# A change to a kernel

A Trainium2 kernel in raw Bass. Each change is traced through the code before it is run; then its result is given, and at the end why.

## The inputs

From the reference program:

~~~python
kernel_name = 'mk_gnn_ffn_d2_gnn_r8_5fb8da'
~~~

The reference program's inputs, by name, type and shape:

~~~text
x: float32 [6250, 256]
src: int32 [100000]
dst: int32 [100000]
L0_gnn_weight: float32 [256, 256]
L0_gnn_attn_l: float32 [4, 64]
L0_gnn_attn_r: float32 [4, 64]
L0_ffn_router_w1: float32 [256, 128]
L0_ffn_router_b1: float32 [128]
L0_ffn_router_w2: float32 [128, 6]
L0_ffn_router_b2: float32 [6]
L0_ffn_expert_w1: float32 [6, 256, 256]
L0_ffn_expert_b1: float32 [6, 256]
L0_ffn_expert_w2: float32 [6, 256, 256]
L0_ffn_expert_b2: float32 [6, 256]
L0_ffn_expert_w3: float32 [6, 256, 256]
L0_ffn_expert_b3: float32 [6, 256]
L1_gnn_W: float32 [256, 256]
L1_gnn_att_src: float32 [4, 64]
L1_gnn_att_dst: float32 [4, 64]
L1_gnn_bias: float32 [256]
L1_ffn_Wg: float32 [256, 8]
L1_ffn_bg: float32 [8]
L1_ffn_W1: float32 [8, 256, 1024]
L1_ffn_b1: float32 [8, 1024]
L1_ffn_W2: float32 [8, 1024, 256]
L1_ffn_b2: float32 [8, 256]
~~~

## The kernel

This version passes the check below. Parts that the changes do not touch are left out, as marked.

~~~python
import concourse.bass as bass
from concourse import mybir
from contextlib import ExitStack
F32 = mybir.dt.float32
I32 = mybir.dt.int32
F32R = mybir.dt.float32r
BF16 = mybir.dt.bfloat16
ALU = mybir.AluOpType
ACT = mybir.ActivationFunctionType
AX = mybir.AxisListType
P = 128
NODES, DIM = 6250, 256
EDGES = 100000
HEADS, CH = 4, 64
TILES = -(-NODES // P)
TAIL = NODES - (TILES - 1) * P
BODY = 7
TRIPS = TILES // BODY
assert TRIPS * BODY == TILES
KC = DIM // P
EPS = 1e-5
MT = 256
# ... lines 23 to 26 left out
NODEROWS = TILES * P
MAXT = -(-NODES // MT)
CAP = (MAXT + 1) * MT
NT = (2 * NODES) // MT + E1 + 2
# ... lines 31 to 34 left out
OFFS = (0, 6 * P, 12 * P)
# ... lines 36 to 49 left out
def freed(eng, sem, n):
    eng.wait_ge(sem, n + 1)
class Chain:
    def __init__(self, eng, sem, base=0):
        self.eng, self.sem, self.base, self.n = eng, sem, base, 0
    def mark(self, ins):
        self.n += 1
        ins.then_inc(self.sem, 1)
    def settle(self):
        self.eng.wait_ge(self.sem, self.base + self.n)
    def link(self, ins):
        self.mark(ins)
        self.settle()
def gnn_moe(nc, out, x, src, dst, L0_gnn_weight, L0_gnn_attn_l, L0_gnn_attn_r, L0_ffn_router_w1, L0_ffn_router_b1, L0_ffn_router_w2, L0_ffn_router_b2, L0_ffn_expert_w1, L0_ffn_expert_b1, L0_ffn_expert_w2, L0_ffn_expert_b2, L0_ffn_expert_w3, L0_ffn_expert_b3, L1_gnn_W, L1_gnn_att_src, L1_gnn_att_dst, L1_gnn_bias, L1_ffn_Wg, L1_ffn_bg, L1_ffn_W1, L1_ffn_b1, L1_ffn_W2, L1_ffn_b2, upto=99):
    with ExitStack() as whole:
        K = Shared()
        K.nc = nc
# ... lines 67 to 72 left out
            def sem(name, indirect=False):
                if indirect:
                    return whole.enter_context(nc.semaphore(f"{tag}_{name}"))
                used.append(stack.enter_context(nc.semaphore(f"{tag}_{name}")))
                return used[-1]
# ... lines 78 to 85 left out
        K.tools = tools
        sb, pb, sem = tools(whole, "g")
        def dram(name, shape, dt=F32):
            return nc.dram_tensor(name, shape, dt, kind="Internal").ap()
        K.T0 = dram("xt_ar", [TILES * P, DIM + 4])
        K.AL = dram("al", [TILES * P, 4])
        K.T1 = dram("h_as", [TILES * P, DIM + 4])
        K.XS = dram("slot_rows", [DUMP + 2 * P, WIDE])
        K.YS = dram("expert_out", [YDUMP + (max(E0, E1) + 1) * MT, DIM])
        K.SRCP = dram("src_padded", [EDGES + SE], I32)
        K.DSTP = dram("dst_padded", [EDGES + SE])
        K.GR = dram("granule_range", [2, NGRAN])
        K.RT = dram("tile_range", [TILES, 2])
        K.X = sb("x", [P, TILES, DIM])
        K.ident = sb("ident", [P, P])
        K.iota = sb("iota", [P, 512])
        K.pid = sb("pid", [P, 1])
        K.valid = sb("valid", [P, 1])
        K.valids = sb("valids", [P, TILES, 1])
        K.dump = sb("dump", [P, TILES, 2])
        K.vneg = sb("vneg", [P, 1])
        K.eps = sb("eps", [P, 1])
        K.tri = sb("tri", [P, P], BF16)
        K.ones = sb("ones", [P, P], BF16)
        K.onesf = sb("onesf", [P, max(TILES, NT)])
        K.POS = sb("slot_of", [P, TILES, 2], I32)
        K.WT = sb("weight_of", [P, TILES, 2])
        K.TE = sb("slot_tiles", [P, NT, 6], I32)
        K.PADS = sb("pads", [P, E1], I32)
        K.LAST = sb("last_pair", [P, 1], I32)
        K.ET = sb("edge_steps", [1, TILES, 3], I32)
        K.AD = sb("as_ad", [P, TILES, 8])
        K.dstI = sb("dst_first", [P, TILES], I32)
        K.srcI = sb("src_first", [P, TILES], I32)
# ... lines 120 to 135 left out
def setup(K, x, src, dst):
    nc = K.nc
    with ExitStack() as stack:
        sb, pb, sem = K.tools(stack, "s")
# ... lines 140 to 151 left out
        with nc.Block() as block:
            @block.gpsimd
            def _(gp):
# ... lines 155 to 157 left out
                nc.gpsimd.memset(K.ident[:, :], 0.0).then_inc(made, 1)
                nc.gpsimd.memset(K.ones[:, :], 1.0).then_inc(made, 1)
# ... lines 160 to 206 left out
            def _(act):
                act.dma_start(K.SRCP[0:EDGES].rearrange("(p e) -> p e", p=EROWS),
                              src.rearrange("(p e) -> p e", p=EROWS)).then_inc(stored, 16)
# ... lines 210 to 212 left out
                for k in range(2):
                    a = k * NODEROWS + NODES
                    act.dma_start(K.YS[a:(k + 1) * NODEROWS, :], zero[0:NODEROWS - NODES, :]).then_inc(stored, 16)
# ... lines 216 to 221 left out
def edge_ranges(K):
    nc = K.nc
    with ExitStack() as stack:
        sb, pb, sem = K.tools(stack, "er")
# ... lines 226 to 229 left out
        last = sb("last", [TILES, 1])
# ... lines 231 to 240 left out
        with nc.Block() as block:
# ... lines 242 to 255 left out
            def _(v):
                ch = Chain(v, step)
# ... lines 258 to 260 left out
                ch.link(nc.vector.tensor_scalar(last[:, :], first[:, :], float(P - 1), None, ALU.add))
                ch.link(nc.vector.tensor_scalar(hi[:, :], hi[:, :], first[:, 0:1], None, ALU.is_ge))
                ch.link(nc.vector.scalar_tensor_tensor(hi[:, :], lo[:, :], last[:, 0:1], hi[:, :], ALU.is_le, ALU.mult))
# ... lines 264 to 273 left out
                assert ch.n == 13
# ... lines 275 to 279 left out
def project(K, tag, pre, gat_weights=None, router=None, gate=None):
    nc = K.nc
    with ExitStack() as stack:
        sb, pb, sem = K.tools(stack, tag)
        routed = not gat_weights
        NC = DIM + 8 if gat_weights else (E0 if router else E1)
        stats = sb("stats", [P, BODY, 6])
        mv = sb("mv", [P, BODY, 2])
        std = sb("std", [P, BODY, 1])
        rstd = sb("rstd", [P, BODY, 1])
        yg = sb("yg", [P, BODY, DIM])
        yT = sb("yT", [P, BODY, KC, P])
        og = sb("og", [P, BODY, NC])
        w = sb("w", [P, KC, R0 if router else NC])
        if gat_weights:
            att = sb("att", [P, 2, DIM])
            prod = sb("prod", [P, 2, DIM])
        else:
            bias = sb("bias", [P, NC])
            E = NC
            Y = sb("Y", [P, TILES, WIDE])
            token = sb("token", [P, TILES])
            lg = sb("lg", [P, BODY, E])
# ... lines 303 to 308 left out
            Mb = sb("Mb", [P, BODY, E], BF16)
            before = sb("before", [P, E], BF16)
# ... lines 311 to 313 left out
            pr = pb("pr", [P, 512])
        if router:
            w2 = sb("w2", [P, NC])
            rb1 = sb("rb1", [P, 1])
            rhT = sb("rhT", [P, BODY, P])
            pR = [pb(f"pR{n}", [P, 512]) for n in range(2)]
        if pre == "attn0":
            rows = sb("rows", [P, BODY, DIM + 4])
            left = sb("left", [P, BODY, 4])
# ... lines 323 to 326 left out
        if pre == "combine":
            rows = sb("rows", [P, 2, BODY, DIM])
        pT = [pb(f"pT{n}", [P, 512]) for n in range(2)]
        pO = [pb(f"pO{n}", [P, 512]) for n in range(2)]
        w_in = sem("w_in")
        w_ready = sem("w_ready")
# ... lines 333 to 338 stand in the diff
        stats_ready = sem("stats_ready")
        std_ready = sem("std_ready")
        y_ready = sem("y_ready")
        y_kept = sem("y_kept")
        pT_ready = sem("pT_ready")
        yT_ready = sem("yT_ready")
        pR_ready = sem("pR_ready")
        rh_ready = sem("rh_ready")
        pO_ready = sem("pO_ready")
        o_ready = sem("o_ready")
# ... lines 349 to 355 left out
        masks = sem("masks")
        ranks = sem("ranks")
        slots_ready = sem("slots_ready")
        moved = sem("moved")
        sent = [sem(f"sent{k}", indirect=True) for k in range(2)] if routed else None
        count_in = sem("count_in")
        lifts = (rows_used, o_ready, pT_ready, y_kept, pO_ready, yT_ready, rh_ready, og_free)
        if routed:
# ... lines 364 to 376 left out
        def tables(ch):
            V = nc.vector
            v = ch.eng
            WT = K.WT
            v.sem_inc(count_in, 1)
            V.tensor_tensor(WT[:, :, 1:2], WT[:, :, 1:2], WT[:, :, 0:1], ALU.subtract).then_inc(exp_in, 1)
            ch.mark(V.tensor_scalar(kt[:, :], K.iota[:, 0:MAXT], float(MT), None, ALU.mult))
            ch.mark(V.tensor_scalar(tj[:, :], K.iota[:, 0:NT], float(MT), None, ALU.mult))
            v.wait_ge(ranks, TRIPS + 1)
            ch.link(V.tensor_copy(cnt[:, :], pr[:, 0:E]))
            ch.mark(V.tensor_tensor(K.PADS[:, 0:E], cnt[:, :], region[:, :], ALU.add))
            ch.link(V.tensor_tensor(cmp[:, :, :], cnt[:, :].rearrange("p (e o) -> p e o", o=1).to_broadcast([P, E, MAXT]),
                                    kt[:, :].rearrange("p (o k) -> p o k", o=1).to_broadcast([P, E, MAXT]), ALU.is_gt))
            ch.link(V.tensor_reduce(nt[:, :].rearrange("p (e o) -> p e o", o=1), cmp[:, :, :], AX.X, ALU.add))
            ch.mark(V.tensor_scalar(skip[:, :], nt[:, :], -float(MT), float(CAP), ALU.mult, ALU.add))
            ch.link(V.tensor_tensor_scan(end[:, :], K.onesf[:, 0:E], nt[:, :], 0.0, ALU.mult, ALU.add))
            ch.mark(V.tensor_scalar(c2[:, 1:NT], K.iota[:, 1:NT], 2.0, end[:, E - 1:E], ALU.mult, ALU.is_lt))
            ch.mark(V.tensor_scalar(ended[:, :], end[:, :], end[:, E - 1:E], None, ALU.is_lt))
            ch.link(V.tensor_tensor(cj[:, :, :], end[:, :].rearrange("p (o e) -> p o e", o=1).to_broadcast([P, NT, E]),
                                    K.iota[:, 0:NT].rearrange("p (j o) -> p j o", o=1).to_broadcast([P, NT, E]), ALU.is_le))
            ch.mark(V.tensor_reduce(half[:, :], c2[:, 1:NT], AX.X, ALU.add))
            ch.mark(V.tensor_reduce(final[:, :], ended[:, :], AX.X, ALU.add))
            ch.link(V.tensor_reduce(te[:, :, 0:1], cj[:, :, :], AX.X, ALU.add))
            ch.mark(V.tensor_copy(K.LAST[:, :], half[:, :]))
            ch.link(V.tensor_tensor(cj[:, :, :], cj[:, :, :], skip[:, :].rearrange("p (o e) -> p o e", o=1).to_broadcast([P, NT, E]), ALU.mult))
            ch.mark(V.tensor_scalar(te[:, :, 0], te[:, :, 0], final[:, 0:1], None, ALU.min))
            ch.link(V.tensor_reduce(te[:, :, 1:2], cj[:, :, :], AX.X, ALU.add))
            ch.link(V.tensor_tensor(te[:, :, 1], te[:, :, 1], tj[:, :], ALU.add))
            ch.mark(V.tensor_scalar(te[:, :, 1], te[:, :, 1], float(E * CAP), None, ALU.min))
            for n, at in ((2, 2), (1, 4)):
                ch.mark(V.memset(te[:, 0:n, at:at + 1], 1.0))
                ch.mark(V.tensor_tensor(te[:, n:NT, at], te[:, n:NT, 0], te[:, 0:NT - n, 0], ALU.not_equal))
            ch.settle()
            for at, less in ((2, -1.0), (4, 0.0)):
                ch.mark(V.tensor_tensor_scan(te[:, :, at + 1], K.onesf[:, 0:NT], te[:, :, at], less, ALU.mult, ALU.add))
            ch.settle()
            ch.mark(V.tensor_copy(K.TE[:, :, :], te[:, :, :]))
            v.wait_ge(exp_out, TRIPS + 1 if router else 1)
            ch.link(V.tensor_scalar(WT[:, :, 0:1], WT[:, :, 1:2], 1.0, None, ALU.add))
            ch.link(V.reciprocal(WT[:, :, 0:1], WT[:, :, 0:1]))
            ch.mark(V.tensor_tensor(WT[:, :, 1:2], WT[:, :, 1:2], WT[:, :, 0:1], ALU.mult))
# ... lines 418 to 429 stand in the diff
            @block.sync
            def _(sp):
                if gat_weights:
                    wd, first, second = gat_weights
                    for k in range(KC):
                        sp.dma_start(w[:, k, 0:DIM], wd[k * P:(k + 1) * P, :]).then_inc(w_in, 16)
                    for n, a in enumerate((first, second)):
                        sp.dma_start(att[:, n, :], a.rearrange("h c -> (h c)").partition_broadcast(P)).then_inc(w_in, 16)
                elif router:
                    r1, b1, r2, b2 = router
                    sp.dma_start(w[:, :, :], r1.rearrange("(k p) n -> p k n", p=P)).then_inc(w_in, 16)
                    sp.dma_start(rb1[:, :], b1.rearrange("(p o) -> p o", o=1)).then_inc(w_in, 16)
                    sp.dma_start(w2[:, :], r2).then_inc(w_in, 16)
                    sp.dma_start(bias[:, :], b2.partition_broadcast(P)).then_inc(w_in, 16)
                else:
                    wg, bg = gate
                    sp.dma_start(w[:, :, :], wg.rearrange("(k p) n -> p k n", p=P)).then_inc(w_in, 16)
                    sp.dma_start(bias[:, :], bg.partition_broadcast(P)).then_inc(w_in, 16)
# ... lines 448 to 458 stand in the diff
                            sp.dma_start(K.T0[bass.ds(r0, BODY * P), :].rearrange("(t p) c -> p t c", p=P),
                                         og[:, :, 0:DIM + 4]).then_inc(stored, 16)
                            sp.dma_start(K.AL[bass.ds(r0, BODY * P), :].rearrange("(t p) c -> p t c", p=P),
                                         og[:, :, DIM + 4:DIM + 8]).then_inc(stored, 16)
                        else:
                            sp.dma_start(K.T1[bass.ds(r0, BODY * P), :].rearrange("(t p) c -> p t c", p=P),
# ... lines 465 to 468 left out
            def _(gp):
                lift(gp, lifts)
                if routed:
                    nc.gpsimd.iota(token[:, :], pattern=[[P, TILES]], base=0, channel_multiplier=1,
                                   allow_small_or_imprecise_dtypes=True).then_inc(token_made, 1)
                def gather(i):
                    for j in range(BODY):
                        t = i * BODY + j
                        freed(gp, rows_used, max(0, t - BODY + 1))
                        gp.indirect_dma_start(rows[:, j, :], None, K.T0,
                                              bass.IndirectOffsetOnAxis(ap=K.dstI[:, t:t + 1], axis=0)).then_inc(gathered[j], 16)
                        gp.indirect_dma_start(left[:, j, :], None, K.AL,
                                              bass.IndirectOffsetOnAxis(ap=K.srcI[:, t:t + 1], axis=0)).then_inc(gathered[j], 16)
                def scatter(i, k):
                    gp.wait_ge(slots_ready, i + 1)
                    freed(gp, y_kept, (i + 1) * BODY)
                    if k == 1:
                        gp.wait_ge(moved, i + 1)
# ... lines 487 to 494 stand in the diff
                        scatter(i - late, 0)
                    if routed and 0 <= i - late - 1 < TRIPS:
                        scatter(i - late - 1, 1)
                if routed:
                    for k in range(2):
                        gp.wait_ge(sent[k], 16 * TILES)
            @block.vector
            def _(v):
                if gat_weights:
                    ch = Chain(v, w_ready)
                    v.wait_ge(w_in, 16 * n_w)
                    for k in range(KC):
                        ch.link(nc.vector.tensor_tensor(prod[:, :, :], att[:, :, :],
                                                        w[:, k:k + 1, 0:DIM].to_broadcast([P, 2, DIM]), ALU.mult))
                        ch.link(nc.vector.tensor_reduce(w[:, k, DIM:DIM + 8],
                                                        prod[:, :, :].rearrange("p n (h c) -> p (n h) c", h=HEADS),
                                                        AX.X, ALU.add))
                if routed:
                    v.wait_ge(token_made, 1)
                    nc.vector.tensor_copy(Y[:, :, DIM], token[:, :]).then_inc(consts, 1)
                    nc.vector.tensor_scalar(rev[:, :], K.iota[:, 0:E], -1.0, float(E), ALU.mult, ALU.add).then_inc(consts, 1)
# ... lines 516 to 523 stand in the diff
                            v.wait_ge(gathered[j], i * 32 + 32)
                        ch.link(nc.vector.tensor_tensor(z[:, :, :], left[:, :, :], rows[:, :, DIM:DIM + 4], ALU.add))
                        ch.link(nc.vector.scalar_tensor_tensor(z[:, :, :], z[:, :, :], 0.01, z[:, :, :], ALU.mult, ALU.max))
                        ch.link(nc.vector.tensor_reduce(z1[:, :, :], z[:, :, :], AX.X, ALU.max))
                        nc.vector.tensor_tensor(z[:, :, :], z[:, :, :], z1[:, :, :].to_broadcast([P, BODY, 4]),
                                                ALU.subtract).then_inc(z_ready, 1)
                        v.wait_ge(exps_done, i + 1)
                        ch.link(nc.vector.tensor_reduce(z1[:, :, :], z[:, :, :], AX.X, ALU.add))
                        ch.link(nc.vector.reciprocal(z1[:, :, :], z1[:, :, :]))
                        ch.link(nc.vector.tensor_tensor(z[:, :, :], z[:, :, :], z1[:, :, :].to_broadcast([P, BODY, 4]), ALU.mult))
                        for j in range(BODY):
                            ch.mark(nc.vector.tensor_tensor(
                                mix[:, j, :].rearrange("p (h c) -> p h c", h=HEADS),
                                rows[:, j, 0:DIM].rearrange("p (h c) -> p h c", h=HEADS),
                                z[:, j, :].rearrange("p (h o) -> p h o", o=1).to_broadcast([P, HEADS, CH]), ALU.mult))
# ... lines 539 to 544 left out
                        for j in range(BODY):
                            Xt = K.X[:, tiles(t0 + j, 1), :].rearrange("p o (h c) -> p (o h) c", h=HEADS)
                            nc.vector.tensor_tensor(Xt, Xt, tmp[:, j:j + 1, :].to_broadcast([P, HEADS, CH]),
# ... lines 548 to 550 left out
                    if pre == "combine":
                        v.wait_ge(rows_in, i * 32 + 32)
                        for j in range(BODY):
                            Xt = K.X[:, tiles(t0 + j, 1), :].rearrange("p o d -> p (o d)")
                            Wt = K.WT[:, tiles(t0 + j, 1), :].rearrange("p o d -> p (o d)")
                            ch.mark(nc.vector.scalar_tensor_tensor(Xt, rows[:, 0, j, :], Wt[:, 0:1], Xt, ALU.mult, ALU.add))
                        ch.settle()
                        for j in range(BODY):
                            Xt = K.X[:, tiles(t0 + j, 1), :].rearrange("p o d -> p (o d)")
                            Wt = K.WT[:, tiles(t0 + j, 1), :].rearrange("p o d -> p (o d)")
                            nc.vector.scalar_tensor_tensor(Xt, rows[:, 1, j, :], Wt[:, 1:2], Xt,
                                                           ALU.mult, ALU.add).then_inc(rows_used, 1)
                        freed(v, rows_used, i * BODY + BODY)
                        v.sem_inc(gate_sem, 1)
                    for j in range(BODY):
                        ch.mark(nc.vector.bn_stats(stats[:, j, :], K.X[:, tiles(t0 + j, 1), :].rearrange("p o d -> p (o d)")))
                    ch.settle()
                    v.sem_inc(gate_sem, 1)
# ... lines 569 to 593 stand in the diff
                    val = lg
                    if router:
                        ch.link(V.tensor_reduce(r[:, :, :], lg[:, :, :], AX.X, ALU.max))
                        V.tensor_tensor(p[:, :, :], lg[:, :, :], r[:, :, :].to_broadcast(te), ALU.subtract).then_inc(exp_in, 1)
                        v.wait_ge(exp_out, i + 1)
                        ch.link(V.tensor_reduce(r[:, :, :], p[:, :, :], AX.X, ALU.add))
                        ch.link(V.reciprocal(r[:, :, :], r[:, :, :]))
                        ch.link(V.tensor_tensor(p[:, :, :], p[:, :, :], r[:, :, :].to_broadcast(te), ALU.mult))
                        val = p
                    for k in range(2):
                        top = K.WT[:, tiles(t0, BODY), k:k + 1]
                        ch.link(V.tensor_reduce(top, val[:, :, :], AX.X, ALU.max))
                        ch.link(V.tensor_tensor(c[0][:, :, :], val[:, :, :], top.to_broadcast(te), ALU.is_equal))
                        ch.link(V.tensor_tensor(c[0][:, :, :], c[0][:, :, :], of_expert(rev), ALU.mult))
                        ch.link(V.tensor_reduce(r[:, :, :], c[0][:, :, :], AX.X, ALU.max))
                        ch.link(V.tensor_tensor(M[k][:, :, :], c[0][:, :, :], r[:, :, :].to_broadcast(te), ALU.is_equal))
                        if k == 0:
                            ch.link(V.scalar_tensor_tensor(val[:, :, :], M[0][:, :, :], -HUGE, val[:, :, :], ALU.mult, ALU.add))
                    for k in range(2):
                        ch.mark(V.tensor_tensor(M[k][:, :, :], M[k][:, :, :], K.valids[:, tiles(t0, BODY), :].to_broadcast(te), ALU.mult))
                    ch.settle()
                    V.tensor_tensor(Mb[:, :, :], M[0][:, :, :], M[1][:, :, :], ALU.add).then_inc(masks, 1)
                    v.wait_ge(ranks, i + 1)
                    ch.link(V.tensor_tensor(rank[:, :, :], pr[:, 0:BODY * E].rearrange("p (t e) -> p t e", e=E), of_expert(region), ALU.add))
                    ch.mark(V.tensor_reduce(here[:, :].rearrange("p (e o) -> p e o", o=1), Mb[:, :, :].rearrange("p t e -> p e t"), AX.X, ALU.add))
                    for k in range(2):
                        ch.mark(V.tensor_tensor(c[k][:, :, :], M[k][:, :, :], rank[:, :, :], ALU.mult))
                    ch.settle()
                    ch.mark(V.tensor_tensor(before[:, :], before[:, :], here[:, :], ALU.add))
                    for k in range(2):
# ... lines 624 to 651 stand in the diff
                            if j == 0:
                                freed(act, og_free, i)
                            if tag != "a0":
                                nc.scalar.activation(K.AD[:, bass.ds(t0 + j, 1), :].rearrange("p o d -> p (o d)"),
                                                     pO[j % 2][:, DIM:DIM + 8], ACT.Copy)
                            nc.scalar.activation(og[:, j, :], pO[j % 2][:, 0:NC], ACT.Copy).then_inc(o_ready, 1)
# ... lines 658 to 664 stand in the diff
                                             ACT.Copy).then_inc(yT_ready, 1)
                        if not gat_weights:
                            nc.scalar.activation(Y[:, bass.ds(t0 + j, 1), 0:DIM].rearrange("p o d -> p (o d)"), yg[:, j, :],
                                                 ACT.Copy).then_inc(y_kept, 1)
# ... lines 669 to 731 stand in the diff
def experts(K, tag, E, wa, ba, H, func, wm, bm, wl, bl):
    nc = K.nc
    HC = H // P
    units = HC + (H // P if wm is not None else 0)
    with ExitStack() as stack:
        sb, pb, sem = K.tools(stack, tag)
# ... lines 738 to 740 left out
        WA = [parts(f"WA{b}", [P, KC, H]) for b in range(2)]
        WL = [parts(f"WL{b}", [P, HC, DIM]) for b in range(2)]
        WM = [parts(f"WM{b}", [P, HC, H]) for b in range(2)] if wm is not None else None
        rawA = sb("rawA", [P, KC, H])
# ... lines 745 to 747 left out
        BA = sb("BA", [P, E * HC])
        BM = sb("BM", [P, E * HC]) if wm is not None else None
# ... lines 750 to 754 left out
        xT = parts("xT", [P, KC, MT])
# ... lines 756 to 759 left out
        pX = [pb(f"pX{b}", [P, KC, MT]) for b in range(2)]
        pH = [pb(f"pH{n}", [P, 512]) for n in range(4)]
        pO = [pb(f"pO{n}", [P, 512]) for n in range(2)]
# ... lines 763 to 783 left out
        o_ready = sem("o_ready")
# ... lines 785 to 787 left out
        lifts = (xT_ready, to_ready, pH_ready, h_ready, wa_split, wm_split, wl_split, o_ready, *pX_ready, *tile_done, *ob_free) + ((l_ready,) if parted else ())
        n_b = 2 if wm is not None else 1
        def field(eng, j, c, top):
            at = slice(j, j + 1) if isinstance(j, int) else bass.ds(j, 1)
            return eng.value_load(K.TE[0:1, at, c:c + 1].rearrange("o a b -> o (a b)"), min_val=0, max_val=top)
        def last_pair(eng):
            return eng.value_load(K.LAST[0:1, 0:1], min_val=0, max_val=(NT - 1) // 2 - 1)
        with nc.Block() as block:
            @block.gpsimd
            def _(gp):
# ... lines 798 to 800 left out
                def split_last(i, b):
                    before = field(gp, i * 2 + b, 3, NT)
# ... lines 803 to 810 left out
                    gp.wait_ge(wl_high, before + 1)
# ... lines 812 to 814 left out
                with gp.Fori(0, gp.snap(last_pair(gp) + 1)) as i:
                    for b in range(2):
                        freed(gp, o_ready, (i * 2 + b + 1) * SUB)
# ... lines 818 to 828 left out
            def _(sp):
# ... lines 830 to 836 left out
                def load(to, in_sem, src, row, rows):
                    sp.dma_start(to[:, :, :], src[bass.ds(row, rows), :].rearrange("(k p) h -> p k h", p=P)).then_inc(in_sem, 16)
                def rows(i, b):
# ... lines 840 to 843 left out
                    sp.dma_start(xs[b][:, :, :], K.XS[bass.ds(r0, MT), :].rearrange("(s p) d -> p s d", p=P)).then_inc(x_in[b], 16)
                def weights(i, b):
                    e = field(sp, i * 2 + b, 0, E - 1)
                    before = field(sp, i * 2 + b, 3, NT)
                    ra = sp.snap(e * DIM)
                    rl = sp.snap(e * H)
                    with sp.If(field(sp, i * 2 + b, 4, 1) > 0):
# ... lines 851 to 857 left out
                        sp.dma_start(rawB[:, :], bl_r[bass.ds(ra, DIM)].partition_broadcast(P)).then_inc(wl_in, 16)
                sp.wait_ge(pad_made, 2)
                for e in range(E):
                    r0 = sp.value_load(K.PADS[0:1, e:e + 1], min_val=0, max_val=BLANK - MT)
                    sp.dma_start(K.XS[bass.ds(r0, MT), :].rearrange("(s p) d -> p s d", p=P), pad[:, e % 2, :, :]).then_inc(padded, 16)
                sp.dma_start(K.XS[E * CAP:E * CAP + MT, :].rearrange("(s p) d -> p s d", p=P), pad[:, E % 2, :, :]).then_inc(padded, 16)
                sp.wait_ge(padded, 16 * (E + 1))
                last = last_pair(sp)
# ... lines 866 to 874 left out
            def _(pe):
                def transpose(i, b):
                    pe.wait_ge(x_in[b], i * 16 + 16)
                    if not isinstance(i, int):
                        freed(pe, xT_ready, i * 2 + b - 1)
                    for s in range(SUB):
                        for k in range(KC):
                            last = nc.tensor.transpose(pX[b][:, k, s * P:(s + 1) * P], xs[b][:, s, k * P:(k + 1) * P], K.ident[:, :])
                    last.then_inc(pX_ready[b], 1)
# ... lines 884 to 889 left out
                def hidden(i, b, W, src, nk, u0):
                    for u in range(HC):
                        if u0 + u - 3 > HC or not u0:
                            freed(pe, h_ready, (i * 2 + b) * units + max(0, u0 + u - 3))
                        for k in range(nk):
                            last = product(pH[(u0 + u) % 4][:, 0:MT], [w[:, k, u * P:(u + 1) * P] for w in W[b]],
                                           [a[:, k, :] for a in src], k == 0, k == nk - 1)
                        last.then_inc(pH_ready, 1)
# ... lines 898 to 908 left out
                def final(i, b):
# ... lines 910 to 912 left out
                    for s in range(SUB):
                        freed(pe, o_ready, (i * 2 + b) * SUB)
                        for k in range(HC):
                            last = product(pO[s][:, 0:DIM], [a[:, k, s * P:(s + 1) * P] for a in act_in[b]],
                                           [w[:, k, :] for w in WL[b]], k == 0, k == HC - 1)
                        last.then_inc(half_ready if s == 0 else tile_done[b], 1)
                pe.wait_ge(biases_in, 16 * n_b)
                last = last_pair(pe)
# ... lines 921 to 940 left out
            def _(act):
                act.wait_ge(biases_in, 16 * n_b)
                with act.Fori(0, act.snap(last_pair(act) + 1)) as i:
                    for b in range(2):
                        e = field(act, i * 2 + b, 0, E - 1)
                        freed(act, tile_done[b], i)
                        for u in range(units):
                            freed(act, pH_ready, (i * 2 + b) * units + u + 1)
                            dst, bias, c = (hT, BA, u) if u < HC else (mT, BM, u - HC)
                            at = bias[:, bass.ds(e * HC + c, 1)]
# ... lines 951 to 953 left out
                            nc.scalar.activation(dst[b][0][:, c, :], pH[u % 4][:, 0:MT], func, bias=at).then_inc(h_ready, 1)
            @block.vector
            def _(v):
# ... lines 957 to 966 left out
                def split_others(i, b, u, before):
# ... lines 968 to 973 left out
                    at = slice(u * size, (u + 1) * size)
                    V.tensor_copy(high[:, at], raw[:, at]).then_inc(wa_high, 1)
                    def rest():
                        v.wait_ge(wa_high, before * HC + (u + 1))
# ... lines 978 to 981 left out
                def low(i, b, following):
                    i2, b2 = (i, 1) if b == 0 else (i + 1, 0)
                    if following:
                        before = field(v, i2 * 2 + b2, 3, NT)
# ... lines 986 to 1010 left out
                def o_out(i, b):
# ... lines 1012 to 1014 left out
                    for s in range(SUB):
# ... lines 1016 to 1019 left out
                        V.tensor_tensor(ob[b][:, s, :], pO[s][:, 0:DIM], BL[b][:, :], ALU.add).then_inc(o_ready, 1)
                for e in range(2):
                    last = V.memset(pad[:, e, :, 0:DIM], 0.0)
                last.then_inc(pad_made, 1)
                last = last_pair(v)
# ... lines 1025 to 1043 left out
def attention(K, bias_in):
    nc = K.nc
    J = range(len(CHUNKS))
    with ExitStack() as stack:
        sb, pb, sem = K.tools(stack, "at")
# ... lines 1049 to 1056 left out
        with nc.Block() as block:
# ... lines 1058 to 1075 left out
            def _(gp):
                gp.wait_ge(gm_ready, 1)
                nc.gpsimd.partition_all_reduce(gt[:, :], gm[:, :], P, bass.bass_isa.ReduceOp.max).then_inc(gm_all, 1)
# ... lines 1079 to 1085 left out
        G = [sb(f"G{j}", [P, CHUNKS[j], DIM + 4]) for j in J]
        OH = [sb(f"OH{j}", [P, CHUNKS[j], P]) for j in J]
        OT = [sb(f"OT{j}", [P, CHUNKS[j], P]) for j in J]
# ... lines 1089 to 1094 left out
        bias = sb("bias", [P, DIM])
# ... lines 1096 to 1114 left out
        chain = sem("chain")
# ... lines 1116 to 1119 left out
        def tile_steps(eng, t):
            at = slice(t, t + 1) if isinstance(t, int) else bass.ds(t, 1)
# ... lines 1122 to 1124 left out
        with nc.Block() as block:
            @block.sync
            def _(sp):
                sp.dma_start(bias[:, :], bias_in.partition_broadcast(P)).then_inc(bias_ld, 16)
                with sp.Fori(0, TILES) as t:
# ... lines 1130 to 1133 left out
                    sp.dma_start(own[:, :], K.T1[bass.ds(r0, P), :]).then_inc(own_in, 16)
                    with sp.Fori(0, n) as g:
# ... lines 1136 to 1138 left out
                        at = [sp.snap(e0 + OFFS[j]) for j in J]
                        for j in J:
                            ne = CHUNKS[j] * P
                            freed(sp, scored[j], s)
                            sp.dma_start(idx[j][:, :], K.SRCP[bass.ds(at[j], ne)].rearrange("(p c) -> p c", p=P)).then_inc(src_in[j], 16)
                            freed(sp, onehots[j], s)
                            sp.dma_start(dcol[j][:, :], K.DSTP[bass.ds(at[j], ne)].rearrange("(p c) -> p c", p=P)).then_inc(dst_in[j], 16)
                            sp.dma_start(drow[j][:, :], K.DSTP[bass.ds(at[j], ne)].partition_broadcast(P)).then_inc(dst_in[j], 16)
            @block.gpsimd
            def _(gp):
                lift(gp, lifts)
                n, s0 = tile_steps(gp, TILES - 1)
                with gp.Fori(0, gp.snap(s0 + n)) as s:
                    for j in J:
# ... lines 1153 to 1155 left out
                        for c in range(CHUNKS[j]):
                            gp.indirect_dma_start(G[j][:, c, :], None, K.T1,
                                                  bass.IndirectOffsetOnAxis(ap=idx[j][:, c:c + 1], axis=0)).then_inc(gathered[j], 16)
            @block.vector
            def _(v):
# ... lines 1161 to 1178 left out
                def weigh(s, j):
                    c = CHUNKS[j]
                    v.wait_ge(ex_ready, s * NJ + j + 1)
                    rows = G[j][:, :, 0:DIM].rearrange("p c (h k) -> p c h k", h=HEADS)
                    ex = G[j][:, :, DIM:DIM + 4].rearrange("p c (h o) -> p c h o", o=1).to_broadcast([P, c, HEADS, CH])
                    V.tensor_tensor(rows, rows, ex, ALU.mult).then_inc(msg_ready, 1)
# ... lines 1185 to 1208 left out
                def tile(t, before):
# ... lines 1210 to 1213 left out
                    V.tensor_copy(cur[:, :], adm[:, bass.ds(t, 1), :].rearrange("p o k -> p (o k)")).then_inc(cur_ready, 1)
# ... lines 1215 to 1221 left out
                    V.tensor_tensor(ACC[:, 0:DIM].rearrange("p (h k) -> p h k", h=HEADS),
                                    own[:, 0:DIM].rearrange("p (h k) -> p h k", h=HEADS),
                                    ex_t.rearrange("p (h o) -> p h o", o=1).to_broadcast([P, HEADS, CH]), ALU.mult).then_inc(own_used, 1)
# ... lines 1225 to 1256 left out
            def _(pe):
                def destinations(s, j):
                    freed(pe, onehots[j], s + 1)
                    freed(pe, scored[j], s)
                    for c in range(CHUNKS[j]):
                        last = nc.tensor.matmul(pAd[j][:, 8 * c:8 * c + 8], OT[j][:, c, :], cur[:, :], start=True, stop=True)
                    last.then_inc(ad_ready, 1)
                def aggregate(s, j):
                    pe.wait_ge(msg_ready, s * NJ + j + 1)
                    for c in range(CHUNKS[j]):
                        last = nc.tensor.matmul(pAgg[:, 0:DIM + 4], OH[j][:, c, :], G[j][:, c, :],
                                                start=(j == 0 and c == 0), stop=(j == NJ - 1 and c == CHUNKS[j] - 1))
                    last.then_inc(agg_done[j], 1)
# ... lines 1270 to 1282 left out
def finish(K, out, combine):
    nc = K.nc
    with ExitStack() as stack:
        sb, pb, sem = K.tools(stack, "f")
        rows = [sb(f"rows{k}", [P, BODY, DIM]) for k in range(4)]
        rows_in = [sem(f"rows_in{b}") for b in range(2)]
# ... lines 1289 to 1291 left out
        with nc.Block() as block:
            @block.scalar
            def _(act):
                for i in range(TRIPS if combine else 0):
# ... lines 1296 to 1298 left out
                    for k in range(2):
                        a = k * NODEROWS + i * BODY * P
                        act.dma_start(rows[2 * b + k][:, :, :],
                                      K.YS[a:a + BODY * P, :].rearrange("(t p) d -> p t d", p=P)).then_inc(rows_in[b], 16)
            @block.vector
            def _(v):
                for i in range(TRIPS if combine else 0):
                    b = i % 2
                    v.wait_ge(rows_in[b], 32 * (i // 2 + 1))
# ... lines 1308 to 1315 left out
            def _(sp):
# ... lines 1317 to 1322 left out
                sp.wait_ge(stored, 16 * (TRIPS + 1))
# ... lines 1324 to 1342 left out
~~~

## The check

Each version is built for the chip and then run in the instruction-level simulator with its race detector on. The run must end, and the outputs must be finite and agree with the reference within bounds. A version can fail by a data race, a semaphore race, a deadlock, NaN or inf, wrong values, a read of memory that it has not written, or a refusal by the build. The simulator fills memory that was never written with NaN and refuses most reads of bytes that still belong to an earlier tile. The race detector takes semaphore waits and drains, with what follows from them, as order. Queue order serves between TensorE's matmuls and transposes, except in the row-tile case below; on another engine it does not order a compute instruction's write after an earlier compute instruction's read, whatever the distance. It also counts as data races, when nothing orders them, two engines on one PSUM bank and 32-partition quadrant, reads included; two matmuls from different row tiles of one tiling mode into one bank and quadrant; and two Pool instructions in which different Q7 cores both read or both write the same 16 partitions, the cores being counted from each operand's start partition. A wait on an engine's compute instruction covers its earlier compute instructions. Most reads of SBUF or PSUM bytes last written under another tensor's name are refused, padding included.

## Change 1, to the kernel above

~~~diff
--- before.py
+++ after.py
@@ -333,6 +333,8 @@
         gathered = [sem(f"gathered{j}", indirect=True) for j in range(BODY)] if pre == "attn0" else None
         rows_in = sem("rows_in")
         rows_used = sem("rows_used")
+        rstd_ready = sem("rstd_ready")
+        place_chain = sem("place_chain")
         chain = sem("chain")
         exps_done = sem("exps_done")
         z_ready = sem("z_ready")
@@ -418,12 +420,11 @@
         n_w = 4 if gat_weights else (4 if router else 2)
         n_tables = (3 if tag == "a0" else 1) if gat_weights else 0
         def load_results(sp, i):
-            at = [sp.snap(i * (BODY * P) + k * NODEROWS) for k in range(2)] if not isinstance(i, int) else [k * NODEROWS for k in range(2)]
             freed(sp, rows_used, i * BODY)
             for k in range(2):
-                a = at[k] if not isinstance(i, int) else at[k]
-                src = K.YS[bass.ds(a, BODY * P), :] if not isinstance(i, int) else K.YS[a:a + BODY * P, :]
-                sp.dma_start(rows[:, k, :, :], src.rearrange("(t p) d -> p t d", p=P)).then_inc(rows_in, 16)
+                a = i * (BODY * P) + k * NODEROWS
+                at = slice(a, a + BODY * P) if isinstance(i, int) else bass.ds(sp.snap(a), BODY * P)
+                sp.dma_start(rows[:, k, :, :], K.YS[at, :].rearrange("(t p) d -> p t d", p=P)).then_inc(rows_in, 16)
         def tiles(t, n):
             return slice(t, t + n) if isinstance(t, int) else bass.ds(t, n)
         with nc.Block() as block:
@@ -448,11 +449,12 @@
                 if gat_weights:
                     if pre == "combine":
                         load_results(sp, 0)
+                        load_results(sp, 1)
                     with sp.Fori(0, TRIPS) as i:
                         r0 = sp.snap(i * (BODY * P))
                         if pre == "combine":
-                            with sp.If(i < TRIPS - 1):
-                                load_results(sp, i + 1)
+                            with sp.If(i < TRIPS - 2):
+                                load_results(sp, i + 2)
                         n_st = sp.snap((i + 1) * (32 if tag == "a0" else 16))
                         freed(sp, o_ready, i * BODY + BODY)
                         if tag == "a0":
@@ -487,8 +489,8 @@
                     for t in range(i * BODY, (i + 1) * BODY):
                         gp.indirect_dma_start(K.XS, bass.IndirectOffsetOnAxis(ap=K.POS[:, t, k:k + 1], axis=0),
                                               Y[:, t, :], None).then_inc(sent[k], 16)
-                late = 1 if pre == "attn0" else 0
-                for i in range(TRIPS + 2):
+                late = 2 if pre == "attn0" else 0
+                for i in range(TRIPS + late + 1):
                     if pre == "attn0" and i < TRIPS:
                         gather(i)
                     if routed and 0 <= i - late < TRIPS:
@@ -516,8 +518,9 @@
                     nc.vector.tensor_scalar(region[:, :], K.iota[:, 0:E], float(CAP), None, ALU.mult).then_inc(consts, 1)
                     nc.vector.memset(before[:, :], 0.0).then_inc(consts, 1)
                     v.wait_ge(consts, 4)
-                def trip(i, per):
+                def update(i):
                     t0 = i * BODY
+                    per = {None: 0, "attn0": 6 + 2 * BODY, "combine": BODY}[pre] + BODY
                     ch = Chain(v, chain, i * per)
                     if pre == "attn0":
                         for j in range(BODY):
@@ -569,25 +572,27 @@
                     for j in range(BODY):
                         last = nc.vector.bn_aggr(mv[:, j, :], stats[:, j, :])
                     last.then_inc(stats_ready, 1)
+                    assert ch.n == per
+                def norm(i):
+                    t0 = i * BODY
                     v.wait_ge(std_ready, i + 1)
-                    ch.link(nc.vector.reciprocal(rstd[:, :, :], std[:, :, :]))
+                    nc.vector.reciprocal(rstd[:, :, :], std[:, :, :]).then_inc(rstd_ready, 1)
+                    v.wait_ge(rstd_ready, i + 1)
                     freed(v, pT_ready, i * BODY)
-                    if not gat_weights:
+                    if routed:
                         freed(v, y_kept, i * BODY)
                     for j in range(BODY):
                         nc.vector.tensor_scalar(yg[:, j, :], K.X[:, tiles(t0 + j, 1), :].rearrange("p o d -> p (o d)"),
                                                 mv[:, j, 0:1], rstd[:, j, :], ALU.subtract, ALU.mult).then_inc(y_ready, 1)
-                    if not gat_weights:
-                        for j in range(BODY):
-                            freed(v, pO_ready, i * BODY + j + 1)
-                            nc.vector.tensor_tensor(lg[:, j, :],
-                                                    pO[j % 2][:, 0:NC], bias[:, :], ALU.add).then_inc(o_ready, 1)
-                    if routed:
-                        freed(v, o_ready, (i + 1) * BODY)
-                        place(ch, i, t0)
-                    return ch.n
-                def place(ch, i, t0):
+                placing = 21 + (4 if router else 0)
+                def place(i):
                     V = nc.vector
+                    t0 = i * BODY
+                    ch = Chain(v, place_chain, i * placing)
+                    freed(v, pO_ready, i + 1)
+                    V.tensor_tensor(lg[:, :, :], pO[0][:, 0:BODY * E].rearrange("p (t e) -> p t e", e=E),
+                                    bias[:, :].rearrange("p (o e) -> p o e", o=1).to_broadcast([P, BODY, E]), ALU.add).then_inc(o_ready, 1)
+                    freed(v, o_ready, i + 1)
                     te = [P, BODY, E]
                     def of_expert(ap):
                         return ap[:, :].rearrange("p (o e) -> p o e", o=1).to_broadcast(te)
@@ -624,28 +629,43 @@
                         ch.mark(V.tensor_reduce(pos[:, :, k:k + 1], c[k][:, :, :], AX.X, ALU.add))
                     ch.settle()
                     ch.link(V.tensor_tensor(pos[:, :, :], pos[:, :, :], K.dump[:, tiles(t0, BODY), :], ALU.add))
-                    if not isinstance(i, int):
+                    assert ch.n == placing, ch.n
+                    if not isinstance(i, int) or i > 0:
                         move(i - 1, t0 - BODY)
                     V.tensor_copy(K.POS[:, tiles(t0, BODY), :], pos[:, :, :]).then_inc(slots_ready, 1)
                 def move(i, t0):
                     v.wait_ge(sent[0], i * (16 * BODY) + 16 * BODY)
                     nc.vector.tensor_scalar(Y[:, tiles(t0, BODY), DIM:DIM + 1].rearrange("p t o -> p (t o)"), token[:, tiles(t0, BODY)],
                                             float(NODEROWS), None, ALU.add).then_inc(moved, 1)
-                per = trip(0, 0)
-                with v.Fori(1, TRIPS) as i:
-                    assert trip(i, per) == per
+                def trip(i):
+                    if not isinstance(i, int) or i + 1 < TRIPS:
+                        norm(i + 1)
+                    if routed:
+                        place(i)
+                    if not isinstance(i, int) or i + 2 < TRIPS:
+                        update(i + 2)
+                update(0)
+                norm(0)
+                update(1)
+                trip(0)
+                with v.Fori(1, TRIPS - 2) as i:
+                    trip(i)
+                trip(TRIPS - 2)
+                trip(TRIPS - 1)
                 if routed:
                     move(TRIPS - 1, (TRIPS - 1) * BODY)
-                    tables(Chain(v, chain, TRIPS * per))
+                    tables(Chain(v, place_chain, TRIPS * placing))
             @block.scalar
             def _(act):
-                with act.Fori(0, TRIPS) as i:
-                    t0 = i * BODY
+                def deviations(i):
                     if pre == "attn0":
                         act.wait_ge(z_ready, i + 1)
                         nc.scalar.activation(z[:, :, :], z[:, :, :], ACT.Exp).then_inc(exps_done, 1)
                     act.wait_ge(stats_ready, i + 1)
                     nc.scalar.activation(std[:, :, :], mv[:, :, 1:2], ACT.Sqrt, bias=K.eps[:, 0:1]).then_inc(std_ready, 1)
+                deviations(0)
+                with act.Fori(0, TRIPS) as i:
+                    t0 = i * BODY
                     def take(j):
                         if gat_weights:
                             freed(act, pO_ready, i * BODY + j + 1)
@@ -658,7 +678,7 @@
                     def hidden(j):
                         act.wait_ge(pR_ready, i * BODY + j + 1)
                         nc.scalar.activation(rhT[:, j, :], pR[j % 2][:, 0:P], ACT.Relu, bias=rb1[:, 0:1]).then_inc(rh_ready, 1)
-                    freed(act, pO_ready, i * BODY)
+                    freed(act, pO_ready, i if routed else i * BODY)
                     for j in range(BODY):
                         freed(act, pT_ready, i * BODY + j + 1)
                         nc.scalar.activation(yT[:, j, :, :].rearrange("p k m -> p (k m)"), pT[j % 2][:, 0:KC * P],
@@ -669,63 +689,79 @@
                         if router:
                             if j:
                                 hidden(j - 1)
-                        elif j:
+                        elif j and gat_weights:
                             take(j - 1)
+                        if j == BODY - 2:
+                            with act.If(i < TRIPS - 1):
+                                deviations(i + 1)
                     if router:
                         hidden(BODY - 1)
                         act.wait_ge(exp_in, i + 1)
                         nc.scalar.activation(p[:, :, :], p[:, :, :], ACT.Exp).then_inc(exp_out, 1)
-                    else:
+                    elif gat_weights:
                         take(BODY - 1)
                 if routed:
                     act.wait_ge(exp_in, TRIPS + 1 if router else 1)
                     nc.scalar.activation(K.WT[:, :, 1:2], K.WT[:, :, 1:2], ACT.Exp).then_inc(exp_out, 1)
             @block.tensor
             def _(pe):
-                with pe.Fori(0, TRIPS) as i:
-                    def transpose(j):
-                        pe.wait_ge(y_ready, i * BODY + j + 1)
-                        freed(pe, yT_ready, i * BODY + max(0, j - 1))
+                def transpose(i, j):
+                    pe.wait_ge(y_ready, i * BODY + j + 1)
+                    freed(pe, yT_ready, i * BODY + max(0, j - 1))
+                    for k in range(KC):
+                        last = nc.tensor.transpose(pT[j % 2][:, k * P:(k + 1) * P], yg[:, j, k * P:(k + 1) * P], K.ident[:, :])
+                    last.then_inc(pT_ready, 1)
+                def outputs(i, j, left, right, n):
+                    if gat_weights:
+                        freed(pe, o_ready, i * BODY + max(0, j - 1))
+                    elif j == 0:
+                        freed(pe, o_ready, i)
+                    out = pO[j % 2][:, 0:NC] if gat_weights else pO[0][:, j * NC:(j + 1) * NC]
+                    for k in range(n):
+                        last = nc.tensor.matmul(out, left(k), right(k), start=(k == 0), stop=(k == n - 1))
+                    if gat_weights or j == BODY - 1:
+                        last.then_inc(pO_ready, 1)
+                def multiply(i, j):
+                    freed(pe, yT_ready, i * BODY + j + 1)
+                    if router:
+                        freed(pe, rh_ready, i * BODY + max(0, j - 1))
                         for k in range(KC):
-                            last = nc.tensor.transpose(pT[j % 2][:, k * P:(k + 1) * P], yg[:, j, k * P:(k + 1) * P], K.ident[:, :])
-                        last.then_inc(pT_ready, 1)
-                    def multiply(j):
-                        freed(pe, yT_ready, i * BODY + j + 1)
-                        if router:
-                            freed(pe, rh_ready, i * BODY + max(0, j - 1))
-                            for k in range(KC):
-                                last = nc.tensor.matmul(pR[j % 2][:, 0:P], w[:, k, :], yT[:, j, k, :], start=(k == 0), stop=(k == KC - 1))
-                            last.then_inc(pR_ready, 1)
-                        else:
-                            freed(pe, o_ready, i * BODY + max(0, j - 1))
-                            for k in range(KC):
-                                last = nc.tensor.matmul(pO[j % 2][:, 0:NC], yT[:, j, k, :], w[:, k, :], start=(k == 0), stop=(k == KC - 1))
-                            last.then_inc(pO_ready, 1)
-                    def second(j):
-                        freed(pe, rh_ready, i * BODY + j + 1)
-                        freed(pe, o_ready, i * BODY + max(0, j - 1))
-                        nc.tensor.matmul(pO[j % 2][:, 0:NC], rhT[:, j, :], w2[:, :], start=True, stop=True).then_inc(pO_ready, 1)
-                    if gat_weights:
-                        pe.wait_ge(w_ready, 2 * KC)
+                            last = nc.tensor.matmul(pR[j % 2][:, 0:P], w[:, k, :], yT[:, j, k, :], start=(k == 0), stop=(k == KC - 1))
+                        last.then_inc(pR_ready, 1)
                     else:
-                        pe.wait_ge(w_in, 16 * n_w)
+                        outputs(i, j, lambda k: yT[:, j, k, :], lambda k: w[:, k, :], KC)
+                def second(i, j):
+                    freed(pe, rh_ready, i * BODY + j + 1)
+                    outputs(i, j, lambda k: rhT[:, j, :], lambda k: w2[:, :], 1)
+                def count(i):
+                    pe.wait_ge(masks, i + 1)
+                    nc.tensor.matmul(pr[:, 0:BODY * E], K.tri[:, :], Mb[:, :, :].rearrange("p t e -> p (t e)"), start=True, stop=False)
+                    for j in range(BODY - 1):
+                        n = BODY - 1 - j
+                        nc.tensor.matmul(pr[:, (j + 1) * E:BODY * E].rearrange("p (t e) -> p t e", e=E), K.ones[:, :],
+                                         Mb[:, j:j + 1, :].to_broadcast([P, n, E]), start=False, stop=False)
+                    nc.tensor.matmul(pr[:, 0:BODY * E].rearrange("p (t e) -> p t e", e=E), K.ones[:, :],
+                                     before[:, :].rearrange("p (o e) -> p o e", o=1).to_broadcast([P, BODY, E]),
+                                     start=False, stop=True).then_inc(ranks, 1)
+                def trip(i):
                     for j in range(BODY + 2):
                         if j < BODY:
-                            transpose(j)
+                            transpose(i, j)
                         if 1 <= j <= BODY:
-                            multiply(j - 1)
+                            multiply(i, j - 1)
                         if router and j >= 2:
-                            second(j - 2)
-                    if routed:
-                        pe.wait_ge(masks, i + 1)
-                        nc.tensor.matmul(pr[:, 0:BODY * E], K.tri[:, :], Mb[:, :, :].rearrange("p t e -> p (t e)"), start=True, stop=False)
-                        for j in range(BODY - 1):
-                            n = BODY - 1 - j
-                            nc.tensor.matmul(pr[:, (j + 1) * E:BODY * E].rearrange("p (t e) -> p t e", e=E), K.ones[:, :],
-                                             Mb[:, j:j + 1, :].to_broadcast([P, n, E]), start=False, stop=False)
-                        nc.tensor.matmul(pr[:, 0:BODY * E].rearrange("p (t e) -> p t e", e=E), K.ones[:, :],
-                                         before[:, :].rearrange("p (o e) -> p o e", o=1).to_broadcast([P, BODY, E]),
-                                         start=False, stop=True).then_inc(ranks, 1)
+                            second(i, j - 2)
+                        if routed and j == 2 and not isinstance(i, int):
+                            count(i - 1)
+                if gat_weights:
+                    pe.wait_ge(w_ready, 2 * KC)
+                else:
+                    pe.wait_ge(w_in, 16 * n_w)
+                trip(0)
+                with pe.Fori(1, TRIPS) as i:
+                    trip(i)
+                if routed:
+                    count(TRIPS - 1)
                 if routed:
                     pe.wait_ge(count_in, 1)
                     nc.tensor.matmul(pr[:, 0:E], K.ones[:, :], before[:, :], start=True, stop=True).then_inc(ranks, 1)
~~~

### Trace

1. The hunks in order.
 - Semaphores: adds `rstd_ready` and `place_chain`.
 - `load_results`: address form rewritten. Sync preloads trips 0 and 1, then trip i+2; touches `rows`, `rows_in`, `rows_used`.
 - Pool: `late` 2 for attn0, loop to `TRIPS + late + 1`; touches `sent`, `moved`, `slots_ready`.
 - Vector: `trip` split into `update`, `norm`, `place`, skewed by two and one trips; touches `stats`, `mv`, `rstd`, `yg`, `lg`, both chains.
 - Routed logits: all in `pO[0]`, with one `pO_ready` and one `o_ready` per trip.
 - Scalar: `deviations(i + 1)` at j = 5 under `If`, and the `pO_ready` count.
 - PE: `outputs`, and `count(i - 1)` inside trip i at j = 2.

2. TRIPS = 7 (49 tiles, BODY 7). Vector order: update0, norm0, update1; trip0 = norm1, place0, update2; the loop runs i = 1..4, so trip4 = norm5, place4, update6; trip5 = norm6, place5; trip6 = place6. Each stage runs exactly seven times, in order. The three chains are numbered by their own trip, so `i * per` and `i * placing` stay consistent.

3. Does `placing` equal its marks? The router adds reduce, reduce, reciprocal, multiply: 4. The k loop gives 5 + 5 + 1 = 11; valids 2 (13); rank 14; here 15; c 17; before 18; pos reductions 20; dump add 21. So 21 and 25 hold. For `update`, combine has 7 marks plus 7 of `bn_stats`. For attn0, 6 links and 7 `mix` marks are printed; the other 7 lie in omitted lines 539 to 544, so that sum cannot be formed fully.

4. `mv` has one buffer. update(i+2) runs `bn_aggr` after norm(i+1) read `mv`; does anything but Vector queue order separate them? `ch.settle()` after the `bn_stats` marks waits on Vector instructions issued after those reads, and a wait covers earlier ones. The ACT read of `mv` by deviations(i+1) ended before norm(i+1) passed `std_ready` i+2. Closed.

5. `stats`: update(i+2) overwrites what update(i+1)'s `bn_aggr` read. Between them norm(i+1) waits `std_ready`, which rests on `stats_ready` i+2. Closed. `std`: deviations(i+1) overwrites it after `stats_ready` i+2, from an instruction later than norm(i)'s reciprocal. `rstd`: norm(i+1) rewrites it after update(i+1)'s settle, later than norm(i)'s readers. The new read of `rstd` follows `v.wait_ge(rstd_ready, i + 1)`; only the reciprocal increments that semaphore, once a trip, and it is not lifted, so the bare count is right.

6. `yg`: norm(i+1) waits `pT_ready` 7(i+1) and, when routed, `y_kept` 7(i+1). For i = 0 that is all seven transposes and seven Y copies of trip 0. Its earlier Vector writes are covered by update(i+1)'s settle. Closed.

7. Routed `pO[0]`: seven groups at columns j*E. Each `start=True` clears bits over the whole bank. Gate groups have two matmuls (k = 0, 1) issued together; the next group starts only after them, and `count` comes between whole groups and uses `pr`. The Trainium skill's PSUM page says such a clear takes bits and leaves data, so finished columns keep their sums. The lone read follows `freed(v, pO_ready, i + 1)`; the next trip's first write waits `freed(pe, o_ready, i)`, which is place(i-1)'s add. No PE write meets the Vector read of that bank. The add has one PSUM input and one SBUF broadcast, which is legal.

8. yT and rhT reuse: ACT trip i waits `pO_ready` i, incremented by the last matmul of trip i-1. MATMULs complete in program order, so earlier readers of `yT` and `rhT` are finished. `pR` is still guarded by `rh_ready`.

9. Can the skew deadlock with router and attn0? ACT at j = 5 of trip i waits for update(i+1). Vector does place(i-1) first, which needs `ranks` i from `count(i - 1)` in PE trip i at j = 2. Before that point PE needs second(0), hence hidden(0), which ACT issues at j = 1. ACT also needs exp_in i in trip i-1; place(i-1) reaches it from `pO_ready` i, with no PE work of trip i. norm(i) ahead of it needs `std_ready` i+1, issued at ACT j = 5 of trip i-1, before that exp wait. In trip 0, update1 waits `exps_done` 2, which ACT reaches using norm0 and no `count`. Last trip: the `If` skips deviations(7) and PE runs `count(6)` after the loop.

10. Pool with late 2, loop value n: gather(n) needs update(n-1), which follows place(n-3); place(n-3) calls move(n-4), needing scatter(n-4, 0) from loop n-2. That is earlier. Next, scatter(n-2, 0) needs place(n-2), whose move(n-3) needs scatter(n-3, 0) from loop n-1. scatter(n-3, 1) needs `moved` n-2, raised in that place. The last value 9 issues scatter(6, 1), fed by the final move(6). With late 0, values 0..7 reach scatter(6, 1) too. Counts on `sent[0]` do not mix: the next scatter waits a `slots_ready` raised after move's wait.

11. `Mb`, `before`, `pr`: place(i) waits `ranks` i+1 before changing `before`, and place(i+1) writes `Mb` later. `count(i)` starts on `masks` i+1, after place(i-1)'s linked read of `pr`. The final count waits `count_in`, after place6 and its settles. `lg` is rewritten only after place(i)'s readers were settled, and its own write is waited by `freed(v, o_ready, i + 1)`. `tables` starts `place_chain` at 7 * `placing`. Closed.

12. Combine: load(1) waits for update0; loop trip i loads i+2 after update(i+1), which already consumed `rows_in` 32(i+2). `rows` is therefore never overwritten early and the counts do not mix. Sync blocks in trip i on update(i+1), which needs ACT trip i-1; that needs og storage of trip i-2, already handled. The `og_free` increment is in omitted lines. Loads reach trip 6 at i = 4. Largest executed source row is 6*896 + 6272 + 896 = 12544 = 2*NODEROWS. A builder bound that ignores the `If` would see 8*896 + 6272 + 896 = 14336 against `YDUMP + (max(E0, E1) + 1) * MT`; YDUMP, E0 and E1 are omitted, so this stays unsettled.

13. No hazard survives in the printed lines. The remaining doubts are build-side: the attn0 mark total, the range of the guarded address, and register use of the longer loop body. The riskiest new access is update(i+2) overwriting the single `mv` after norm(i+1), closed by `ch.settle()` before `bn_aggr` and norm's `std_ready` wait. The forecast is a pass.

Verdict before the run: it passes the check (chance of passing: 82 in 100).

### Result

The version passed the check.

## Why change 1 passed

A near version deadlocked:

~~~text
DeadlockException: Deadlock detected!
simulate(): machine quiescent with 17 timeline(s) still parked — deadlock:
  core 0 I-1693: parked on SemWait { wait: SyncWait { sync_type: semaphore, id: 175, ant_name: Some("a1_ranks"), wait_mode: sem_ge_imm, wait_value: Some(1), wait_reg: None }, receive_overhead_ns: 7 }
  core 0 I-2423: parked on SemWait { wait: SyncWait { sync_type: semaphore, id: 156, ant_name: Some("a1_z_ready"), wait_mode: sem_ge_reg, wait_value: None, wait_reg: Some("Activation_tmp_2420") }, receive_overhead_ns: 8 }
[cut]
~~~

From that version to this one:

~~~diff
--- before.py
+++ after.py
@@ -665,5 +665,4 @@
                     nc.scalar.activation(std[:, :, :], mv[:, :, 1:2], ACT.Sqrt, bias=K.eps[:, 0:1]).then_inc(std_ready, 1)
                 deviations(0)
-                deviations(1)
                 with act.Fori(0, TRIPS) as i:
                     t0 = i * BODY
@@ -693,4 +692,7 @@
                         elif j and gat_weights:
                             take(j - 1)
+                        if j == BODY - 2:
+                            with act.If(i < TRIPS - 1):
+                                deviations(i + 1)
                     if router:
                         hidden(BODY - 1)
@@ -699,6 +701,4 @@
                     elif gat_weights:
                         take(BODY - 1)
-                    with act.If(i < TRIPS - 2):
-                        deviations(i + 2)
                 if routed:
                     act.wait_ge(exp_in, TRIPS + 1 if router else 1)
~~~

The most fragile place is the wait `deviations(i + 1)` places on Scalar. Update(i+1) follows place(i-1) on Vector. Place(i-1) needs `ranks` from `count(i - 1)`, which PE issues only at j = 2 of trip i, after `multiply(i, 1)`. That multiply needs Scalar's second `yT` copy of the same trip.

`if j == BODY - 2:` puts the wait at j = 5, so the copies for j = 0 to 5 and `hidden(0)` are already issued; `count` can run, then place, then update.

In the near version `deviations(i + 2)` stood at the end of the trip. The message shows an immediate wait for `a1_ranks` of 1, which fits place(0), and a register wait on `a1_z_ready`, which can only be the call inside the loop. The register's value is not printed; i = 0 and value 3 follow from the code. Scalar then waits for update(2), Vector for count(0), and PE trip 1 for `yT` copies that Scalar has not reached: a cycle. The other parked entries are cut.

The deciding rule comes from the code: each engine issues its stream in order, so a wait must not stand before work its own producer needs.

On a chip. No chip run of this version is shown, and a pass in the simulator leaves that open.

The trace in hindsight. The forecast was right. Step 9 decided it: it walked the Scalar, Vector and PE cycle, found `count(i - 1)` at j = 2 served by work issued before Scalar's j = 5, and checked both ends of the loop. That is the cycle the near version closed.

Step 2 is false in a count: "The three chains are numbered by their own trip". Two Chains are numbered by trip, on `chain` and `place_chain`; `rstd_ready` is a plain semaphore.

The build and run settle step 3's attn0 sum, through `assert ch.n == per`, and step 12's address bound and step 13's register doubt. Step 12 also leaned on the omitted `og_free` increment. The 21 and 25 marks, 12544 rows and Pool trips 0 to 9 recount correctly.

To carry over. When stages are skewed across engines, place each lookahead wait after the work in its own queue that its producer needs, tracing that producer through every engine back to the waiting queue, for the first, middle and last trips.
